# A change to a kernel

A Trainium2 kernel in raw Bass. Each change is traced through the code before it is run; then its result is given, and at the end why.

## The inputs

From the reference program:

~~~python
kernel_name = 'mk_xattn_ffn_d1_seqx_r4_a8d2b6'
~~~

The reference program's inputs, by name, type and shape:

~~~text
x: float32 [16, 256, 256]
ctx_1024: float32 [16, 77, 256]
L0_xattn_w_q: float32 [256, 256]
L0_xattn_b_q: float32 [256]
L0_xattn_w_k: float32 [256, 256]
L0_xattn_b_k: float32 [256]
L0_xattn_w_v: float32 [256, 256]
L0_xattn_b_v: float32 [256]
L0_xattn_w_o: float32 [256, 256]
L0_xattn_b_o: float32 [256]
L0_ffn_router_w: float32 [256, 8]
L0_ffn_gate_w: float32 [8, 256, 1024]
L0_ffn_up_w: float32 [8, 256, 1024]
L0_ffn_down_w: float32 [8, 1024, 256]
~~~

## The kernel

This version passes the check below. Parts that the changes do not touch are left out, as marked.

~~~python
from contextlib import ExitStack
import numpy as np
import concourse.bass as bass
from concourse import mybir
from concourse.alu_op_type import AluOpType as ALU
F32 = mybir.dt.float32
F16 = mybir.dt.float16
I32 = mybir.dt.int32
U32 = mybir.dt.uint32
ACT = mybir.ActivationFunctionType
AX = mybir.AxisListType
P = 128
B, S, D = 16, 256, 256
KS = 77
H, DK = 16, 16
E, F = 8, 1024
T = B * S
KC = D // P
NT = S // P
FC = F // P
HG = 4
UNITS = NT * H // HG
VW = DK + 1
EPS = 1e-5
WS = 32.0
S_SCALE = 1.0 / (WS * WS * 4.0)
H_DOWN = 1.0 / 256.0
TS = 256
TILE = P
LEAST = 4
PAD = LEAST * TILE
TILES = 2 * T // TILE + LEAST * E
REGION = T + PAD
RW = D + E + 1
WCOLS = 3 * KC * F
PIECE = 512
PIECES = WCOLS // PIECE
EARLY_AT = (2, 6)
FIRST_WEIGHTS = (1, 2, 0)
PIECES_AT = (0, 3, 6, 9, 12)
PREPARING = 2
LOADING = 2
AHEAD = 3
HELD_FROM = 11
STEPS = 2
FS = FC // STEPS
RSQRT_SEED = 0x5F3759DF
LN_STEPS = 1 + 3 + 9 + 1
LOW_ON_ACT = (0, 1, 2, 3, 4, 5, 6)
ROUTE = 3
STAGES = 6
SCATTER = NT * 16
CHUNKS = 12
HEADS = P // DK
SPREAD = HEADS * 16
BY_SP = 5
class At:
    def __init__(self, plus, reg=None, times=0):
        self.plus, self.reg, self.times = plus, reg, times
    def __add__(self, n):
        return At(self.plus + n, self.reg, self.times)
    def __sub__(self, n):
        return self + (-n)
    def value(self, per, k=0):
        n = per * self.plus + k
        return n if self.reg is None else self.reg * (per * self.times) + n
def after(eng, sem, value):
    if not isinstance(value, int) or value > 0:
        eng.wait_ge(sem, value)
def apart(eng, passed):
    eng.sem_inc(passed, 1)
def build(nc, x, ctx_t, w_q, b_q, w_k, b_k, w_v, b_v, w_o, b_o, router_w, gate_w, up_w, down_w, out):
    rows_dram = nc.dram_tensor("expert_rows", (E * REGION, RW), F32, kind="Internal").ap()
    x_tiles = x.rearrange("(b t p) d -> b p t d", t=NT, p=P)
    out_tiles = out[0:T, :].rearrange("(b t p) d -> b p t d", t=NT, p=P)
    with ExitStack() as stack:
        def sb(name, shape, dt=F32):
            return stack.enter_context(nc.sbuf_tensor(name, shape, dt))
        def bank(name):
            return stack.enter_context(nc.psum_tensor(name, [P, 512], F32))
        def sem(name):
            return stack.enter_context(nc.semaphore(name))
        ident = sb("ident", [P, P])
        ident16 = sb("ident16", [P, P], F16)
        before = sb("before", [P, P], F16)
# ... lines 86 to 103 left out
        bv32 = sb("bv32", [KS, D])
# ... lines 105 to 121 left out
        cx_hi = sb("cx_hi", [P, KC, KS], F16)
        cx_lo = sb("cx_lo", [P, KC, KS], F16)
        k_full = sb("k_full", [P, KC, KS])
        v_full = sb("v_full", [KS, D])
# ... lines 126 to 178 left out
        ps_att, ps_a, ps_r, ps_c = banks[4:8]
# ... lines 180 to 185 left out
        ps_y = banks[4]
        ps_xt = ps_a[:, 0:KC * TILE].bitcast(F16).rearrange("p (c l s) -> p c l s", c=KC, l=2)
        passed = sem("passed")
        w_in = [sem(f"w_in{n}") for n in range(4)]
# ... lines 190 to 192 left out
        w_hi_ready = sem("w_hi_ready")
        w_lo_ready = sem("w_lo_ready")
        bias_ready = sem("bias_ready")
        const_base = sem("const_base")
# ... lines 197 to 204 left out
        q_made = sem("q_made")
        q_hi_ready = sem("q_hi_ready")
        q_lo_ready = sem("q_lo_ready")
        cx_hi_ready = sem("cx_hi_ready")
        cx_lo_ready = sem("cx_lo_ready")
        kv_made = sem("kv_made")
        kv_full = sem("kv_full")
        k_part = sem("k_part")
        v_part = sem("v_part")
        kd_ready = sem("kd_ready")
        kd_clear = sem("kd_clear")
        zero_set = sem("zero_set")
        s_made = sem("s_made")
        max_ready = sem("max_ready")
        shifted = sem("shifted")
        exp_ready = sem("exp_ready")
        p_turned = sem("p_turned")
        pt_hi_ready = sem("pt_hi_ready")
        p_rest = sem("p_rest")
        lo_by_act = sem("lo_by_act")
        lo_by_dve = sem("lo_by_dve")
        pv_made = sem("pv_made")
        inv_ready = sem("inv_ready")
        att_ready = sem("att_ready")
        at_turned = sem("at_turned")
# ... lines 230 to 280 left out
        def load_expert(eng, e):
            for m, w in enumerate((gate_w, up_w)):
                eng.dma_start(e_stage[:, m * KC * F:(m + 1) * KC * F].rearrange("p (c f) -> p c f", c=KC),
                              w[bass.ds(e, 1), :, :].rearrange("a (c p) f -> p (a c) f", p=P)).then_inc(e_in, 16)
            eng.dma_start(e_stage[:, 2 * KC * F:].rearrange("p (c d) -> p c d", c=FC),
                          down_w[bass.ds(e, 1), :, :].rearrange("a (c p) d -> p (a c) d", p=P)).then_inc(e_in, 16)
        def chunk_of_second(eng, n):
            m, k = divmod(n, CHUNKS // 3)
            cols = slice(n * PIECE, (n + 1) * PIECE)
            if m < 2:
                c, half = divmod(k, 2)
                eng.dma_start(e_stage[:, cols], (gate_w, up_w)[m][1, c * P:(c + 1) * P, half * PIECE:(half + 1) * PIECE]).then_inc(e1_in, 16)
            else:
                rows_of = PIECE // D * P
                eng.dma_start(e_stage[:, cols].rearrange("p (c d) -> p c d", d=D),
                              down_w[1, k * rows_of:(k + 1) * rows_of, :].rearrange("(c p) d -> p c d", p=P)).then_inc(e1_in, 16)
        def landed(eng, j, plus=0):
            for half in scattered:
                after(eng, half, j.value(SCATTER, plus))
        def rows_at(j):
            return 2 if j.reg is None and j.plus == B - 1 else j.plus % 2
        def spread_key(eng, par, h):
            own = slice(h * DK, (h + 1) * DK)
            eng.dma_start(k_diag[own, par, :, :, h, :], k_parts[own]).then_inc(kd_ready, 16)
        def batches(eng, body, last_rounds):
            for first in range(STAGES):
                body(*[At(first - stage) if first >= stage else None for stage in range(STAGES)])
            with eng.Fori(0, (B - STAGES) // 2) as k:
                for odd in range(2):
                    body(*[At(STAGES + odd - stage, k, 2) for stage in range(STAGES)])
            for first in range(B, B + 2):
                body(*[At(first - stage) if first - stage < B else None for stage in range(STAGES)])
            last_rounds(At(B - 1), At(B - 2), At(B - 3))
        def early_pieces(n):
            first, end = EARLY_AT
            per = PIECES // (end - first)
            if n and n.reg is None and first <= n.plus < end:
                return range((n.plus - first) * per, (n.plus - first + 1) * per)
            return ()
        def is_first(j):
            return bool(j) and j.reg is None and j.plus == 0
        def ps_x(j):
            return ps_c if is_first(j) else ps_a
        def unit(c, b, a, u):
            at, v = (c, u + UNITS) if u < 0 else (b, u) if u < UNITS else (a, u - UNITS)
            return (at, v) if at else None
        def low_done(eng, i, u):
            back, v = divmod(u, UNITS)
            on_act = v in LOW_ON_ACT
            done = [w for w in range(v + 1) if (w in LOW_ON_ACT) == on_act]
            per = len(LOW_ON_ACT) if on_act else UNITS - len(LOW_ON_ACT)
            after(eng, lo_by_act if on_act else lo_by_dve, i.value(per, per * back + len(done)))
        def of_act(u):
            return len([w for w in LOW_ON_ACT if w <= u])
        def pieces_at(j, s):
            n = j * STEPS + s
            return range(PIECES_AT[n], PIECES_AT[n + 1])
        def tile_count(eng, e):
            least = LEAST if e else AHEAD + LOADING
            return eng.value_load(tiles_i[0:1, e:e + 1], min_val=least, max_val=T // TILE)
        @block.sync
        def _(sp):
            weights = (w_q, w_k, w_v, w_o)
            def load_weight(n):
                sp.dma_start(w_stage[:, n, :, :], weights[n].rearrange("(c p) e -> p c e", p=P)).then_inc(w_in[n], 16)
# ... lines 346 to 350 left out
            sp.dma_start(bk[:], b_k).then_inc(r_in, 16)
            sp.dma_start(bv[:], b_v.partition_broadcast(KS)).then_inc(r_in, 16)
            sp.dma_start(bo[:], b_o.partition_broadcast(1)).then_inc(r_in, 16)
            sp.dma_start(r_stage[:], router_w.rearrange("(c p) e -> p c e", p=P)).then_inc(r_in, 16)
            load_weight(3)
            sp.dma_start(xres[:], x_tiles[0]).then_inc(xres_in, 16)
            def load_a(j):
                after(sp, xn_ready, j.value(NT))
                sp.dma_start(xin[:], x_tiles[bass.ds(j.value(1), 1)].rearrange("a p t d -> p (a t) d")).then_inc(x_in, 16)
                after(sp, cx_lo_ready, j.value(1))
                sp.dma_start(cx[:], ctx_t[bass.ds(j.value(1), 1)].rearrange("a (c p) k -> p (a c) k", p=P)).then_inc(cx_in, 16)
            def store_c(j):
                after(sp, x2_ready, j.value(1, 1))
                sp.dma_start(out_tiles[bass.ds(j.value(1), 1)].rearrange("a p t d -> p (a t) d"), x2[:]).then_inc(x2_out, 16)
            def load_c(j):
                after(sp, x2_ready, j.value(1))
                sp.dma_start(xres[:], x_tiles[bass.ds(j.value(1), 1)].rearrange("a p t d -> p (a t) d")).then_inc(xres_in, 16)
            def spread_keys(j, heads=range(HEADS)):
                after(sp, k_part, j.value(2, 2))
                apart(sp, passed)
                after(sp, s_made, j.value(UNITS, -UNITS))
                apart(sp, passed)
                for h in heads:
                    spread_key(sp, j.plus % 2, h)
            def round_of(j):
                load_a(j)
                spread_keys(j - 1)
                store_c(j - 3)
                load_c(j - 2)
# ... lines 380 to 390 left out
            def load_second(chunks):
                for n in chunks:
                    after(sp, e1_in, 16 * n)
                    chunk_of_second(sp, n)
            def load_rows(g):
                after(sp, raw_free, g)
                sp.dma_start(raw[:], rows_dram[g * TILE:(g + 1) * TILE, :]).then_inc(raw_in, 16)
# ... lines 398 to 412 left out
            def pad_expert(e):
                at = sp.value_load(pad_i[0:1, e:e + 1], min_val=0, max_val=E * REGION - PAD)
                sp.dma_start(rows_dram[bass.ds(at, PAD), :].rearrange("(s p) w -> p s w", p=P),
                             pads[:]).then_inc(pad_out, 16)
# ... lines 417 to 444 left out
        def _(pe):
            def three(dst, a_hi, a_lo, b_hi, b_lo, chunks, ends=True):
                for c in range(chunks):
                    pe.matmul(dst, a_hi(c), b_hi(c), start=c == 0, stop=False)
                    pe.matmul(dst, a_hi(c), b_lo(c), start=False, stop=False)
                    mm = pe.matmul(dst, a_lo(c), b_hi(c), start=False, stop=ends and c == chunks - 1)
                return mm
            def first_use(j, sem, value):
                if j.reg is None and j.plus == 0:
                    pe.wait_ge(sem, value)
            def turn_x(j):
                after(pe, xn_ready, j.value(NT, NT))
                if not is_first(j):
                    after(pe, kv_full, j.value(KC + 1, KC + 1))
                for t in range(NT):
                    for c in range(KC):
                        mm = pe.transpose(ps_x(j)[:, c * S + t * P:c * S + (t + 1) * P], xn[:, t, c * P:(c + 1) * P], ident[:])
                mm.then_inc(xt_turned, 1)
            def project_kv(j):
                after(pe, cx_lo_ready, j.value(1, 1))
                after(pe, q_lo_ready, j.value(KC))
                after(pe, kv_full, j.value(KC + 1))
                first_use(j, w_lo_ready, 2)
                for m in range(KC):
                    three(ps_a[:, m * KS:(m + 1) * KS],
                          lambda c: w_hi[:, 1, c, m * P:(m + 1) * P], lambda c: w_lo[:, 1, c, m * P:(m + 1) * P],
                          lambda c: cx_hi[:, c, :], lambda c: cx_lo[:, c, :], KC)
                three(ps_a[0:KS, KC * KS:KC * KS + D], lambda c: cx_hi[:, c, :], lambda c: cx_lo[:, c, :],
                      lambda c: w_hi[:, 2, c, :], lambda c: w_lo[:, 2, c, :], KC).then_inc(kv_made, 1)
            def project_q(j):
                after(pe, xt_lo_ready, j.value(1, 1))
                first_use(j, w_lo_ready, 3)
                for m in range(KC):
                    mm = three(ps_x(j)[:, m * S:(m + 1) * S],
                               lambda c: w_hi[:, 0, c, m * P:(m + 1) * P], lambda c: w_lo[:, 0, c, m * P:(m + 1) * P],
                               lambda c: xt_hi[:, c, :], lambda c: xt_lo[:, c, :], KC)
                mm.then_inc(q_made, 1)
            def score(i, par, u):
                t, v = divmod(u, UNITS // NT)
                m, half = divmod(v, 2)
                if u == 0:
                    after(pe, q_lo_ready, i.value(KC, KC))
                    after(pe, kd_ready, i.value(SPREAD, SPREAD))
                after(pe, shifted, i.value(UNITS, u - 1))
                keys = [k_diag[:, par, l, m, half * HG:(half + 1) * HG, :].rearrange("p h k -> p (h k)") for l in range(2)]
                three(ps_score[u % 2][:, 0:HG * KS],
                      lambda c: q_hi[:, par, m, t * P:(t + 1) * P], lambda c: q_lo[:, par, m, t * P:(t + 1) * P],
                      lambda c: keys[0], lambda c: keys[1], 1).then_inc(s_made, 1)
            def turn_probs(i, u):
                after(pe, exp_ready, i.value(UNITS, u + 1))
                low_done(pe, i, u - 2)
                for h in range(HG):
                    mm = pe.matmul(ps_probs[u % 2][0:KS, h * P:(h + 1) * P], probs[:, u % 2, h, :], ident[:], is_transpose=True,
                                   start=h == 0, stop=h == HG - 1)
                mm.then_inc(p_turned, 1)
            def take_high(i, u):
                after(pe, pt_hi_ready, i.value(UNITS, u + 1))
                pe.matmul(ps_probs[u % 2][0:KS, :], minus16[0:KS, 0:KS], pt_hi[:, u % 2, :],
                          start=False, stop=True, skip_group_check=True).then_inc(p_rest, 1)
            def weigh_values(i, par, u):
# ... lines 505 to 510 left out
                for g in range(HG):
                    h = v * HG + g
                    mm = three(ps_att[:, h * VW:(h + 1) * VW],
                               lambda c: pt_hi[:, u % 2, g * P:(g + 1) * P], lambda c: pt_lo[:, u % 2, g * P:(g + 1) * P],
                               lambda c: v_parts[:, par, 0, h, :], lambda c: v_parts[:, par, 1, h, :], 1)
                mm.then_inc(pv_made, 1)
            def turn_att(j):
                after(pe, att_ready, j.value(NT, NT))
                after(pe, x2_ready, j.value(1))
                for t in range(NT):
                    for c in range(KC):
                        mm = pe.transpose(ps_c[:, c * S + t * P:c * S + (t + 1) * P], att[:, t, c * P:(c + 1) * P], ident[:])
                mm.then_inc(at_turned, 1)
            def project_o(j):
                after(pe, at_lo_ready, j.value(1, 1))
                first_use(j, w_lo_ready, 4)
                first_use(j, bo_ready, 5)
                for t in range(NT):
                    mm = three(ps_c[:, t * D:(t + 1) * D],
                               lambda c: at_hi[:, c, t * P:(t + 1) * P], lambda c: at_lo[:, c, t * P:(t + 1) * P],
                               lambda c: w_hi[:, 3, c, :], lambda c: w_lo[:, 3, c, :], KC, False)
                    mm = pe.matmul(ps_c[:, t * D:(t + 1) * D], row_ones[:], bo_parts[:], start=False, stop=True)
                mm.then_inc(o_made, 1)
            def turn_x2(r, par):
                after(pe, row_ready, r.value(2, 2))
                after(pe, slots_ready, r.value(1))
                parts = rows[:, par, :, 0:D].bitcast(F16)
                for c in range(KC):
                    for l in range(2):
                        for t in range(NT):
                            mm = pe.transpose(ps_x2t[:, c, l, t * P:(t + 1) * P],
                                              parts[:, t, l * D + c * P:l * D + (c + 1) * P], ident16[:])
                mm.then_inc(x2_turned, 1)
            def router(r):
                after(pe, x2t_ready, r.value(1, 1))
                first_use(r, w_lo_ready, 5)
                for t in range(NT):
                    mm = three(ps_logits[:, t, :],
                               lambda c: x2t[:, c, 0, t * P:(t + 1) * P], lambda c: x2t[:, c, 1, t * P:(t + 1) * P],
                               lambda c: r_hi[:, c, :], lambda c: r_lo[:, c, :], KC)
                mm.then_inc(logits_made, 1)
            def ranks(r):
                after(pe, both_ready, r.value(1, 1))
                pe.matmul(ps_ranks[0], before[:], both16[:, 0, :], start=True, stop=True)
                pe.matmul(ps_ranks[1], before[:], both16[:, 1, :], start=True, stop=False)
                pe.matmul(ps_ranks[1], ones16[:], both16[:, 0, :], start=False, stop=True)
                pe.matmul(ps_ranks[2], ones16[:], both16[:, 0, :], start=True, stop=False)
                pe.matmul(ps_ranks[2], ones16[:], both16[:, 1, :], start=False, stop=True).then_inc(ranks_made, 1)
            pe.wait_ge(const_ready, 9)
            def body(n, a, b, c, r, z):
                extra = {0: [(z, ranks)],
                         1: [(not is_first(a) and a, turn_x), (c, turn_att)],
                         2: [(a, project_q)],
                         6: [(is_first(n) and n, turn_x)],
                         3: [(c, project_o)],
                         4: [(r, lambda r: turn_x2(r, r.plus % 2))],
                         5: [(r, router)],
                         7: [(n, project_kv)]}
                for u in range(UNITS):
                    if at := unit(c, b, a, u + 2):
                        score(at[0], at[0].plus % 2, at[1])
                    if (at := unit(c, b, a, u - 1)) and at[1] in LOW_ON_ACT:
                        take_high(*at)
                    if at := unit(c, b, a, u - 2):
                        weigh_values(at[0], at[0].plus % 2, at[1])
                    if b:
                        turn_probs(b, u)
                    for at, stage in extra.get(u, []):
                        if at:
                            stage(at)
            def turn_rows(g):
                pe.wait_ge(raw_in, g * 16 + 16)
                parts = raw[:, 0:D].bitcast(F16)
                for c in range(KC):
                    for l in range(2):
                        mm = pe.transpose(ps_xt[:, c, l, :], parts[:, l * D + c * P:l * D + (c + 1) * P], ident16[:])
                mm.then_inc(xg_turned, 1)
            def gate_up(g, parity, s, part=range(FS)):
                if s == 0 and part[0] == 0:
                    pe.wait_ge(xg_ready, g + 1)
                for k in part:
                    f = s * FS + k
                    for m, dst in ((0, ps_gate[s]), (1, ps_up[s])):
                        at = lambda c: m * KC * F + c * F + f * P
                        mm = three(dst[:, k * TILE:(k + 1) * TILE],
                                   lambda c: e_hi[:, parity, at(c):at(c) + P], lambda c: e_lo[:, parity, at(c):at(c) + P],
                                   lambda c: xg[:, c, 0, :], lambda c: xg[:, c, 1, :], KC)
                if part[-1] == FS - 1:
                    mm.then_inc(gu_made, 1)
            def down(g, parity, s, back=0, part=range(FS)):
                pe.wait_ge(h_lo_ready, g * STEPS + (s + 1 - back * STEPS))
                if s == 0 and part[0] == 0:
                    after(pe, y_ready, g)
                for k in part:
                    f = s * FS + k
                    at = 2 * KC * F + f * D
                    pe.matmul(ps_y[:, 0:D], h_hi[:, f, :], e_hi[:, parity, at:at + D], start=f == 0, stop=False)
                    pe.matmul(ps_y[:, 0:D], h_hi[:, f, :], e_lo[:, parity, at:at + D], start=False, stop=False)
                    mm = pe.matmul(ps_y[:, 0:D], h_lo[:, f, :], e_hi[:, parity, at:at + D], start=False, stop=f == FC - 1)
                if s == STEPS - 1 and part[-1] == FS - 1:
                    mm.then_inc(y_made, 1)
            def tile(g, parity, parity_before, follows, goes_on):
                gate_up(g, parity, 0)
                if follows:
                    down(g, parity_before, 1, 1)
                if goes_on:
                    turn_rows(g + 1)
                gate_up(g, parity, 1)
                down(g, parity, 0)
# ... lines 620 to 674 left out
        def _(act):
            def split_weight(n):
                act.wait_ge(w_in[n], 16)
                act.activation(w_hi[:, n, :, :], w_stage[:, n, :, :], ACT.Copy, scale=WS).then_inc(w_hi_ready, 1)
            def split_later():
                split_weight(3)
                act.wait_ge(r_in, 80)
                act.activation(r_hi[:], r_stage[:], ACT.Copy, scale=WS).then_inc(w_hi_ready, 1)
                act.wait_ge(bias_ready, 6)
            def clear_keys(par):
                act.wait_ge(zero_set, 1)
                act.activation(k_diag[:, par].rearrange("p l c h k -> p (l c h k)"),
                               zero[:].broadcast_to([P, 2 * KC * HEADS * KS]), ACT.Copy).then_inc(kd_clear, 1)
            def spread_half():
                act.wait_ge(kd_clear, 1)
                act.wait_ge(k_part, 2)
                for h in range(BY_SP, HEADS):
                    spread_key(act, 0, h)
# ... lines 693 to 695 left out
            def split_x(j):
                after(act, xt_turned, j.value(1, 1))
                after(act, q_made, j.value(1))
                act.activation(xt_hi[:].rearrange("p c s -> p (c s)"), ps_x(j)[:], ACT.Copy).then_inc(xt_hi_ready, 1)
            def split_q(j, par):
                after(act, q_made, j.value(1, 1))
                after(act, s_made, j.value(UNITS, -UNITS))
                for m in range(KC):
                    act.activation(q_hi[:, par, m, :], ps_x(j)[:, m * S:(m + 1) * S], ACT.Identity,
                                   bias=bq32[:, m:m + 1]).then_inc(q_hi_ready, 1)
            def exponentials(i, u):
                after(act, shifted, i.value(UNITS, u + 1))
                act.activation(probs[:, u % 2, :, :], probs[:, u % 2, :, :], ACT.Exp, scale=S_SCALE).then_inc(exp_ready, 1)
            def split_probs(i, u):
                after(act, p_turned, i.value(UNITS, u + 1))
                after(act, pv_made, i.value(UNITS, u - 1))
                act.activation(pt_hi[:, u % 2, :], ps_probs[u % 2][0:KS, :], ACT.Copy).then_inc(pt_hi_ready, 1)
            def split_att(j):
                after(act, at_turned, j.value(1, 1))
                after(act, o_made, j.value(1))
                act.activation(at_hi[:].rearrange("p c s -> p (c s)"), ps_c[:], ACT.Copy).then_inc(at_hi_ready, 1)
            def copy_x2(r):
                after(act, x2_turned, r.value(1, 1))
                act.activation(x2t[:].rearrange("p c l s -> p (c l s)"), ps_x2t[:].rearrange("p c l s -> p (c l s)"),
                               ACT.Copy).then_inc(x2t_ready, 1)
            def split_weights(e, parity, n):
                cols = slice(n * PIECE, (n + 1) * PIECE)
                act.activation(e_hi[:, parity, cols], e_stage[:, cols], ACT.Copy, scale=WS).then_inc(e_hi_ready, 1)
            def router_exp(r):
                after(act, shift_ready, r.value(1, 1))
                act.activation(expl[:], expl[:], ACT.Exp, scale=1.0 / WS).then_inc(expl_ready, 1)
            def low_probs(i, u):
                after(act, p_rest, i.value(len(LOW_ON_ACT), of_act(u)))
                act.activation(pt_lo[:, u % 2, :], ps_probs[u % 2][0:KS, :], ACT.Copy).then_inc(lo_by_act, 1)
            def norm(j, which, src, dst, used, per, ready, m):
                after(act, ln, m.value(LN_STEPS, LN_STEPS))
                after(act, used, j.value(per))
                for t in range(NT):
                    at = which * NT + t
                    act.activation(dst[:, t, :], src[:, t, :], ACT.Identity, bias=ln_bias[:, at:at + 1],
                                   scale=ln_rstd[:, at:at + 1]).then_inc(ready, 1)
# ... lines 737 to 758 left out
            def silu(g, s):
                act.wait_ge(gu_made, g * STEPS + (s + 1))
                act.activation(g_act[:, s, :], ps_gate[s][:], ACT.Silu, scale=1.0 / WS).then_inc(silu_ready, 1)
            def high_h(g, s):
                act.wait_ge(h_ready, g * STEPS + (s + 1))
                act.activation(h_hi[:, s * FS:(s + 1) * FS, :].rearrange("p f t -> p (f t)"), h_full[:, s, :],
                               ACT.Copy).then_inc(h_hi_ready, 1)
            def silu_step(g, s):
                silu(g, s)
                high_h(g, s)
            def fetch(k, function):
                after(act, seeded, k)
                act.activation(seed[:], ident[0:1, 0:1], function).then_inc(seeded, 1)
# ... lines 772 to 796 left out
            for e in range(E):
                n = tile_count(act, e)
                prepare = LOADING + PREPARING if e + 1 < E else 0
                for j in range(0 if e else AHEAD, prepare):
                    if e and j == LOADING:
                        act.wait_ge(e_in, 48 * (e + 1))
                    for s in range(STEPS):
                        silu_step(j if e == 0 else act.snap(first + j), s)
                        if j >= LOADING:
                            for piece in pieces_at(j - LOADING, s):
# ... lines 807 to 816 left out
        def _(dve):
            def twos(ap):
                return ap.unsqueeze(2)
            def low_weight(k, n):
                dve.wait_ge(w_hi_ready, k)
                dve.scalar_tensor_tensor(w_lo[:, n, :, :].rearrange("p c e -> p (c e)"),
                                         w_stage[:, n, :, :].rearrange("p c e -> p (c e)"), WS,
                                         w_hi[:, n, :, :].rearrange("p c e -> p (c e)"), ALU.mult, ALU.subtract).then_inc(w_lo_ready, 1)
            def prepare():
                dve.memset(ln_mv[:], 0.0).then_inc(bias_ready, 1)
                dve.memset(bo_parts[:], 0.0).then_inc(bo_ready, 1)
                dve.memset(row_ones[:], WS).then_inc(bo_ready, 1)
                dve.wait_ge(bias_ready, 1)
            def prepare_first(n0):
                for k, n in enumerate(FIRST_WEIGHTS):
                    low_weight(k + 1, n)
                low_x(n0)
                dve.wait_ge(const_ready, 9)
                dve.tensor_copy(expert_f[:], expert_i[:]).then_inc(bias_ready, 1)
                dve.tensor_copy(next_row[:], region_i[:]).then_inc(bias_ready, 1)
                dve.wait_ge(r_in, 80)
                for full, scaled in ((bq, bq32), (bk, bk32), (bv, bv32)):
                    dve.tensor_scalar(scaled[:], full[:], WS, None, ALU.mult).then_inc(bias_ready, 1)
                dve.tensor_scalar(bo_wide[:], bo[:], WS, None, ALU.mult).then_inc(bo_ready, 1)
                dve.wait_ge(bias_ready, 6)
            def prepare_later():
                dve.wait_ge(bo_ready, 3)
                dve.tensor_copy(bo_parts[0:1, :], bo_wide[:]).then_inc(bo_ready, 1)
                dve.wait_ge(bo_ready, 4)
                dve.tensor_tensor(bo_parts[2 * DK:2 * DK + 1, :], bo_wide[:], bo_parts[0:1, :], ALU.subtract).then_inc(bo_ready, 1)
                low_weight(4, 3)
                dve.wait_ge(w_hi_ready, 5)
                dve.scalar_tensor_tensor(r_lo[:], r_stage[:], WS, r_hi[:], ALU.mult, ALU.subtract).then_inc(w_lo_ready, 1)
            def sum_x(j, which, src, come, per, ready):
                after(dve, come, j.value(per, per))
                for t in range(NT):
                    ins = dve.bn_stats(ln_stats[:, which * NT + t, :], src[:, t, :])
                ins.then_inc(ready, 1)
            def statistics(m, n, c):
                cols = slice(0 if n else NT, 2 * NT if c else NT)
                var, tmp, rstd, bias, mv = ln_var[:, cols], ln_tmp[:, cols], ln_rstd[:, cols], ln_bias[:, cols], ln_mv[:, cols, :]
                done = 0
                def step(ins):
                    nonlocal done
                    ins.then_inc(ln, 1)
                    done += 1
                def settle():
                    after(dve, ln, m.value(LN_STEPS, done))
# ... lines 865 to 873 left out
                settle()
                step(dve.tensor_scalar(var, mv[:, :, 1], EPS, None, ALU.add))
                yield
                settle()
# ... lines 878 to 882 left out
                if c:
                    after(dve, x2n_ready, c.value(NT))
                step(dve.tensor_scalar(rstd.bitcast(I32), tmp.bitcast(I32), -1.0, float(RSQRT_SEED), ALU.mult, ALU.add))
                for _ in range(3):
                    yield
# ... lines 888 to 891 left out
                    step(dve.scalar_tensor_tensor(tmp, tmp, -0.5, var, ALU.mult, ALU.mult))
                    yield
                    settle()
                    step(dve.scalar_tensor_tensor(rstd, tmp, 1.5, rstd, ALU.add, ALU.mult))
                yield
                settle()
                step(dve.scalar_tensor_tensor(bias, mv[:, :, 0], -1.0, rstd, ALU.mult, ALU.mult))
                assert done == LN_STEPS
            def low_x(j):
                after(dve, xt_hi_ready, j.value(1, 1))
                dve.tensor_tensor(xt_lo[:].rearrange("p c s -> p (c s)"), ps_x(j)[:], xt_hi[:].rearrange("p c s -> p (c s)"),
                                  ALU.subtract).then_inc(xt_lo_ready, 1)
            def full_kv(j):
                after(dve, kv_made, j.value(1, 1))
                after(dve, k_part, j.value(2))
                after(dve, v_part, j.value(2))
                for m in range(KC):
                    dve.tensor_scalar(k_full[:, m, :], ps_a[:, m * KS:(m + 1) * KS], bk32[:, m:m + 1], None,
                                      ALU.add).then_inc(kv_full, 1)
                dve.tensor_tensor(v_full[:], ps_a[0:KS, KC * KS:KC * KS + D], bv32[:], ALU.add).then_inc(kv_full, 1)
            def high_rows(r, par):
                after(dve, x2n_ready, r.value(NT, NT))
                if par < 2:
                    landed(dve, r, -SCATTER)
                dve.tensor_copy(rows[:, par, :, 0:D].bitcast(F16)[:, :, 0:D], x2n[:]).then_inc(row_hi_ready, 1)
            def low_q(j, par):
                after(dve, q_hi_ready, j.value(KC, KC))
                for m in range(KC):
                    dve.scalar_tensor_tensor(q_lo[:, par, m, :], ps_x(j)[:, m * S:(m + 1) * S], bq32[:, m:m + 1],
                                             q_hi[:, par, m, :], ALU.add, ALU.subtract).then_inc(q_lo_ready, 1)
            def scores(u):
                return ps_score[u % 2][:, 0:HG * KS].rearrange("p (h k) -> p h k", h=HG)
            def maximum(i, u):
                after(dve, s_made, i.value(UNITS, u + 1))
                dve.tensor_reduce(row_max[:, u % 2, :], scores(u), AX.X, ALU.max).then_inc(max_ready, 1)
            def shift(i, u):
                after(dve, max_ready, i.value(UNITS, u + 1))
                after(dve, p_turned, i.value(UNITS, u - 1))
                dve.tensor_tensor(probs[:, u % 2, :, :], scores(u), twos(row_max[:, u % 2, :]).broadcast_to([P, HG, KS]),
                                  ALU.subtract).then_inc(shifted, 1)
            def low_probs(i, u):
                after(dve, pt_hi_ready, i.value(UNITS, u + 1))
                dve.tensor_tensor(pt_lo[:, u % 2, :], ps_probs[u % 2][0:KS, :], pt_hi[:, u % 2, :],
                                  ALU.subtract).then_inc(lo_by_dve, 1)
            def normalize(i, t):
                heads = ps_att[:, 0:H * VW].rearrange("p (h w) -> p h w", h=H)
                after(dve, pv_made, i.value(UNITS, (t + 1) * UNITS // NT))
                dve.reciprocal(inv_sum[:], heads[:, :, DK]).then_inc(inv_ready, 1)
                after(dve, inv_ready, i.value(NT, t + 1))
                after(dve, at_turned, i.value(1))
                dve.tensor_tensor(att[:, t, :].rearrange("p (h w) -> p h w", h=H), heads[:, :, 0:DK],
                                  twos(inv_sum[:]).broadcast_to([P, H, DK]), ALU.mult).then_inc(att_ready, 1)
            def low_att(j):
                after(dve, at_hi_ready, j.value(1, 1))
                dve.tensor_tensor(at_lo[:].rearrange("p c s -> p (c s)"), ps_c[:], at_hi[:].rearrange("p c s -> p (c s)"),
                                  ALU.subtract).then_inc(at_lo_ready, 1)
            def residual(j):
                after(dve, o_made, j.value(1, 1))
                after(dve, xres_in, j.value(16, 16))
                after(dve, x2_out, j.value(16))
                after(dve, x2n_ready, j.value(NT))
                dve.scalar_tensor_tensor(x2[:].rearrange("p t d -> p (t d)"), ps_c[:], 1.0 / (WS * WS),
                                         xres[:].rearrange("p t d -> p (t d)"), ALU.mult, ALU.add).then_inc(x2_ready, 1)
            def wide(ap):
                return ap.unsqueeze(2).broadcast_to([P, NT, E])
            def route_top(r):
                done = 0
                def step(ins):
                    nonlocal done
                    ins.then_inc(route, 1)
                    done += 1
                def settle():
                    after(dve, route, r.value(ROUTE, done))
# ... lines 965 to 981 left out
                settle()
                dve.tensor_tensor(both16[:], pick[:, :, 0, :], pick[:, :, 1, :], ALU.add).then_inc(both_ready, 1)
            def combine_weights(r, par):
                after(dve, expl_ready, r.value(1, 1))
                done = 0
                def step(ins):
                    nonlocal done
                    ins.then_inc(route_w, 1)
                    done += 1
# ... lines 991 to 1008 left out
                def step(ins):
                    nonlocal done
                    ins.then_inc(route_s, 1)
                    done += 1
                def settle():
                    after(dve, route_s, r.value(4, done))
# ... lines 1015 to 1027 left out
            def low_weights(e, parity, n):
                cols = slice(n * PIECE, (n + 1) * PIECE)
                dve.wait_ge(e_hi_ready, e * PIECES + (n + 1))
                dve.scalar_tensor_tensor(e_lo[:, parity, cols], e_stage[:, cols], WS, e_hi[:, parity, cols],
                                         ALU.mult, ALU.subtract).then_inc(e_lo_ready, 1)
# ... lines 1033 to 1035 left out
                def between():
                    for chain in under_way:
                        next(chain, None)
                def finish(chain):
                    for _ in chain:
                        pass
                def start(chain):
                    under_way.append(chain)
# ... lines 1044 to 1102 left out
            def make_tables():
                dve.wait_ge(slots_ready, B)
                done = 0
                def step(ins):
                    nonlocal done
                    ins.then_inc(counted, 1)
                    done += 1
                    dve.wait_ge(counted, done)
# ... lines 1111 to 1116 left out
                dve.tensor_copy(pad_i[:], next_row[0:1, :]).then_inc(tables_ready, 1)
                dve.tensor_scalar(rest_i[:], tiles_f[:, E - 1:E], -1.0, None, ALU.add).then_inc(tables_ready, 1)
            def take_rows(g):
                dve.wait_ge(xg_turned, g + 1)
                after(dve, gu_made, g * STEPS)
                dve.tensor_copy(xg[:], ps_xt).then_inc(xg_ready, 1)
                after(dve, tail_kept, g)
                dve.tensor_copy(tail_in[:], raw[:, D:RW]).then_inc(raw_free, 1)
            def keep_tail(g):
                dve.wait_ge(raw_free, g + 1)
                after(dve, meta_ready, g * 2)
                dve.tensor_copy(tail[:], tail_in[:]).then_inc(tail_kept, 1)
            def finish(g, e):
                dve.wait_ge(added, g * 16)
                dve.wait_ge(tail_kept, g)
                dve.tensor_copy(tok_row[:], tail[:, E:E + 1].bitcast(U32)).then_inc(meta_ready, 1)
                dve.tensor_copy(w_row[:], tail[:, e:e + 1]).then_inc(meta_ready, 1)
                dve.wait_ge(meta_ready, g * 2)
                dve.wait_ge(y_made, g)
                dve.tensor_scalar(y_sb[:], ps_y[:, 0:D], w_row[:], 8.0 / WS, ALU.mult, ALU.mult).then_inc(y_ready, 1)
            def combine(g, s):
                dve.wait_ge(silu_ready, g * STEPS + (s + 1))
                dve.scalar_tensor_tensor(h_full[:, s, :], ps_up[s][:], H_DOWN, g_act[:, s, :],
                                         ALU.mult, ALU.mult).then_inc(h_ready, 1)
            def low_h(g, s):
                dve.wait_ge(h_hi_ready, g * STEPS + (s + 1))
                dve.tensor_tensor(h_lo[:, s * FS:(s + 1) * FS, :].rearrange("p f t -> p (f t)"), h_full[:, s, :],
                                  h_hi[:, s * FS:(s + 1) * FS, :].rearrange("p f t -> p (f t)"), ALU.subtract).then_inc(h_lo_ready, 1)
# ... lines 1145 to 1159 left out
                def run(*chains):
                    left = list(chains)
                    while left:
                        left = [chain for chain in left if next(chain, False) is None]
# ... lines 1164 to 1230 left out
        def _(pool):
# ... lines 1232 to 1254 left out
            def write_pads():
                pool.wait_ge(const_ready, 9)
                pool.wait_ge(ones_set, 4)
                pool.dma_start(rows_dram[0:AHEAD * TILE, :].rearrange("(s p) w -> p s w", p=P), pads[:, 0:AHEAD, :]).then_inc(pad_ahead, 16)
                pool.dma_start(out[T:T + TS, :].rearrange("(s p) d -> p s d", p=P), pads[:, 0:TS // P, 0:D]).then_inc(added, 16)
            def split_expert(pieces):
                pool.wait_ge(e_in, 48)
                for n in pieces:
                    cols = slice(n * PIECE, (n + 1) * PIECE)
                    pool.tensor_scalar(e_stage[:, cols], e_stage[:, cols], WS, None, ALU.mult).then_inc(e_scaled, 1)
                    pool.wait_ge(e_scaled, n + 1)
                    pool.tensor_copy(e_hi[:, 0, cols], e_stage[:, cols]).then_inc(e_hi_ready, 1)
                    pool.wait_ge(e_hi_ready, n + 1)
                    pool.tensor_tensor(e_lo[:, 0, cols], e_stage[:, cols], e_hi[:, 0, cols], ALU.subtract).then_inc(e_lo_ready, 1)
            def split_cx(j):
                after(pool, cx_in, j.value(16, 16))
                after(pool, kv_made, j.value(1))
                apart(pool, passed)
                pool.tensor_copy(cx_hi[:], cx[:]).then_inc(cx_hi_ready, 1)
                after(pool, cx_hi_ready, j.value(1, 1))
                pool.tensor_tensor(cx_lo[:], cx[:], cx_hi[:], ALU.subtract).then_inc(cx_lo_ready, 1)
            def split_kv(j, par):
                after(pool, kv_full, j.value(KC + 1, KC + 1))
                after(pool, kd_ready, j.value(SPREAD))
                apart(pool, passed)
                pool.tensor_copy(k_parts[:, 0, :, :], k_full[:]).then_inc(k_part, 1)
                after(pool, k_part, j.value(2, 1))
                pool.tensor_tensor(k_parts[:, 1, :, :], k_full[:], k_parts[:, 0, :, :], ALU.subtract).then_inc(k_part, 1)
                after(pool, pv_made, j.value(UNITS, -UNITS))
                v_heads = v_full[:].rearrange("k (h w) -> k h w", h=H)
                apart(pool, passed)
                pool.tensor_copy(v_parts[:, par, 0, :, 0:DK], v_heads).then_inc(v_part, 1)
                after(pool, v_part, j.value(2, 1))
                pool.tensor_tensor(v_parts[:, par, 1, :, 0:DK], v_heads, v_parts[:, par, 0, :, 0:DK], ALU.subtract).then_inc(v_part, 1)
            def make_rows(j, par):
                if par < 2:
                    landed(pool, j, -SCATTER)
                parts = rows[:, par, :, 0:D].bitcast(F16)
                apart(pool, passed)
                pool.tensor_copy(rows[:, par, :, RW - 1].bitcast(I32), token_i[:]).then_inc(row_ready, 1)
                after(pool, row_hi_ready, j.value(1, 1))
                after(pool, row_ready, j.value(2, 1))
                pool.tensor_tensor(parts[:, :, D:2 * D], x2n[:], parts[:, :, 0:D], ALU.subtract).then_inc(row_ready, 1)
                pool.tensor_scalar(token_i[:], token_i[:], float(S), None, ALU.add).then_inc(token_ready, 1)
                after(pool, token_ready, j.value(1, 1))
            def scatter(r, par, apart_by, part=range(2 * NT)):
                if r.reg is None and r.plus == 0:
                    pool.wait_ge(pad_ahead, 16)
                after(pool, row_ready, r.value(2, 2))
# ... lines 1304 to 1314 left out
            def body(n, a, b, c, r, z):
# ... lines 1316 to 1326 left out
                if pieces := early_pieces(n):
                    split_expert(pieces)
            def add(g):
                pool.wait_ge(added, g * 16 + 16)
                pool.wait_ge(y_ready, g + 1)
                apart(pool, passed)
                pool.indirect_dma_start(out, bass.IndirectOffsetOnAxis(tok_row[:], 0),
                                        y_sb[:], None, compute_op=ALU.add).then_inc(added, 16)
            def last_rounds(c, r, z):
                make_rows(r, rows_at(r))
                scatter(z, rows_at(z), 2)
                scatter(r, rows_at(r), 2, range(0, 1))
                make_rows(c, rows_at(c))
                scatter(r, rows_at(r), 2, range(1, 4))
                pool.wait_ge(x2_out, 16 * B)
                add(0)
                scatter(c, rows_at(c), 0)
# ... lines 1344 to 1350 left out
def kernel(**inputs):
# ... lines 1352 to 1368 left out
    args = [nc.dram_tensor(n, a.shape, mybir.dt.from_np(a.dtype), kind="ExternalInput").ap() for n, a in arrays.items()]
    args.append(nc.dram_tensor("out_0", (T + TS, D), F32, kind="ExternalOutput").ap())
# ... lines 1371 to 1374 left out
~~~

## The check

Each version is built for the chip and then run in the instruction-level simulator with its race detector on. The run must end, and the outputs must be finite and agree with the reference within bounds. A version can fail by a data race, a semaphore race, a deadlock, NaN or inf, wrong values, a read of memory that it has not written, or a refusal by the build. The simulator fills memory that was never written with NaN and refuses most reads of bytes that still belong to an earlier tile.

## Change 1, to the kernel above

~~~diff
--- before.py
+++ after.py
@@ -53,7 +53,7 @@
 CHUNKS = 12
 HEADS = P // DK
 SPREAD = HEADS * 16
-BY_SP = 5
+BY_SP = 4
 class At:
     def __init__(self, plus, reg=None, times=0):
         self.plus, self.reg, self.times = plus, reg, times
@@ -214,6 +214,7 @@
         kd_ready = sem("kd_ready")
         kd_clear = sem("kd_clear")
         zero_set = sem("zero_set")
+        k_first = sem("k_first")
         s_made = sem("s_made")
         max_ready = sem("max_ready")
         shifted = sem("shifted")
@@ -319,6 +320,8 @@
             return ()
         def is_first(j):
             return bool(j) and j.reg is None and j.plus == 0
+        def ps_v(j):
+            return ps_r[0:KS, 0:D] if is_first(j) else ps_a[0:KS, KC * KS:KC * KS + D]
         def ps_x(j):
             return ps_c if is_first(j) else ps_a
         def unit(c, b, a, u):
@@ -460,16 +463,20 @@
                     for c in range(KC):
                         mm = pe.transpose(ps_x(j)[:, c * S + t * P:c * S + (t + 1) * P], xn[:, t, c * P:(c + 1) * P], ident[:])
                 mm.then_inc(xt_turned, 1)
-            def project_kv(j):
+            def project_k(j):
                 after(pe, cx_lo_ready, j.value(1, 1))
                 after(pe, q_lo_ready, j.value(KC))
                 after(pe, kv_full, j.value(KC + 1))
-                first_use(j, w_lo_ready, 2)
+                first_use(j, w_lo_ready, 1)
                 for m in range(KC):
-                    three(ps_a[:, m * KS:(m + 1) * KS],
+                    mm = three(ps_a[:, m * KS:(m + 1) * KS],
                           lambda c: w_hi[:, 1, c, m * P:(m + 1) * P], lambda c: w_lo[:, 1, c, m * P:(m + 1) * P],
                           lambda c: cx_hi[:, c, :], lambda c: cx_lo[:, c, :], KC)
-                three(ps_a[0:KS, KC * KS:KC * KS + D], lambda c: cx_hi[:, c, :], lambda c: cx_lo[:, c, :],
+                if is_first(j):
+                    mm.then_inc(k_first, 1)
+            def project_v(j):
+                first_use(j, w_lo_ready, 2)
+                three(ps_v(j), lambda c: cx_hi[:, c, :], lambda c: cx_lo[:, c, :],
                       lambda c: w_hi[:, 2, c, :], lambda c: w_lo[:, 2, c, :], KC).then_inc(kv_made, 1)
             def project_q(j):
                 after(pe, xt_lo_ready, j.value(1, 1))
@@ -561,11 +568,10 @@
                 extra = {0: [(z, ranks)],
                          1: [(not is_first(a) and a, turn_x), (c, turn_att)],
                          2: [(a, project_q)],
-                         6: [(is_first(n) and n, turn_x)],
                          3: [(c, project_o)],
                          4: [(r, lambda r: turn_x2(r, r.plus % 2))],
                          5: [(r, router)],
-                         7: [(n, project_kv)]}
+                         7: [(n, project_k), (is_first(n) and n, turn_x), (n, project_v)]}
                 for u in range(UNITS):
                     if at := unit(c, b, a, u + 2):
                         score(at[0], at[0].plus % 2, at[1])
@@ -830,7 +836,6 @@
             def prepare_first(n0):
                 for k, n in enumerate(FIRST_WEIGHTS):
                     low_weight(k + 1, n)
-                low_x(n0)
                 dve.wait_ge(const_ready, 9)
                 dve.tensor_copy(expert_f[:], expert_i[:]).then_inc(bias_ready, 1)
                 dve.tensor_copy(next_row[:], region_i[:]).then_inc(bias_ready, 1)
@@ -839,6 +844,8 @@
                     dve.tensor_scalar(scaled[:], full[:], WS, None, ALU.mult).then_inc(bias_ready, 1)
                 dve.tensor_scalar(bo_wide[:], bo[:], WS, None, ALU.mult).then_inc(bo_ready, 1)
                 dve.wait_ge(bias_ready, 6)
+                full_k(n0)
+                low_x(n0)
             def prepare_later():
                 dve.wait_ge(bo_ready, 3)
                 dve.tensor_copy(bo_parts[0:1, :], bo_wide[:]).then_inc(bo_ready, 1)
@@ -901,14 +908,19 @@
                 after(dve, xt_hi_ready, j.value(1, 1))
                 dve.tensor_tensor(xt_lo[:].rearrange("p c s -> p (c s)"), ps_x(j)[:], xt_hi[:].rearrange("p c s -> p (c s)"),
                                   ALU.subtract).then_inc(xt_lo_ready, 1)
-            def full_kv(j):
-                after(dve, kv_made, j.value(1, 1))
+            def full_k(j):
+                if is_first(j):
+                    dve.wait_ge(k_first, 1)
                 after(dve, k_part, j.value(2))
-                after(dve, v_part, j.value(2))
                 for m in range(KC):
                     dve.tensor_scalar(k_full[:, m, :], ps_a[:, m * KS:(m + 1) * KS], bk32[:, m:m + 1], None,
                                       ALU.add).then_inc(kv_full, 1)
-                dve.tensor_tensor(v_full[:], ps_a[0:KS, KC * KS:KC * KS + D], bv32[:], ALU.add).then_inc(kv_full, 1)
+            def full_kv(j):
+                after(dve, kv_made, j.value(1, 1))
+                if not is_first(j):
+                    full_k(j)
+                after(dve, v_part, j.value(2))
+                dve.tensor_tensor(v_full[:], ps_v(j), bv32[:], ALU.add).then_inc(kv_full, 1)
             def high_rows(r, par):
                 after(dve, x2n_ready, r.value(NT, NT))
                 if par < 2:
@@ -1274,12 +1286,14 @@
                 after(pool, cx_hi_ready, j.value(1, 1))
                 pool.tensor_tensor(cx_lo[:], cx[:], cx_hi[:], ALU.subtract).then_inc(cx_lo_ready, 1)
             def split_kv(j, par):
-                after(pool, kv_full, j.value(KC + 1, KC + 1))
+                after(pool, kv_full, j.value(KC + 1, KC if is_first(j) else KC + 1))
                 after(pool, kd_ready, j.value(SPREAD))
                 apart(pool, passed)
                 pool.tensor_copy(k_parts[:, 0, :, :], k_full[:]).then_inc(k_part, 1)
                 after(pool, k_part, j.value(2, 1))
                 pool.tensor_tensor(k_parts[:, 1, :, :], k_full[:], k_parts[:, 0, :, :], ALU.subtract).then_inc(k_part, 1)
+                if is_first(j):
+                    pool.wait_ge(kv_full, KC + 1)
                 after(pool, pv_made, j.value(UNITS, -UNITS))
                 v_heads = v_full[:].rearrange("k (h w) -> k h w", h=H)
                 apart(pool, passed)
~~~

### Trace

1. Hunks in order.
- `BY_SP` 5 to 4: `spread_half` on ACT covers `range(BY_SP, HEADS)`; touches `kd_ready`, `k_diag`.
- New semaphore `k_first`.
- New `ps_v(j)`: `ps_r[0:KS, 0:D]` for batch 0, otherwise the old `ps_a[0:KS, KC*KS:KC*KS+D]`.
- `project_kv` splits into `project_k` (waits `w_lo_ready` 1, increments `k_first` for batch 0) and `project_v` (waits `w_lo_ready` 2, increments `kv_made`).
- PE `body`: the first `turn_x` moves from unit 6 to unit 7, between `project_k` and `project_v`.
- DVE `prepare_first`: `low_x(n0)` moves to the end, after a new `full_k(n0)`.
- `full_kv` splits; the K part is skipped for batch 0; V is read from `ps_v(j)`.
- POOL `split_kv`: batch 0 waits `kv_full` >= 2 for K, then >= 3 for V.

2. `BY_SP`. HEADS = 8 and SPREAD = 128. ACT now issues heads 4..7, adding 64 to `kd_ready`. Does SP issue heads 0..3? The SP call for batch 0 is in left-out lines 380 to 390. `BY_SP` is used in the printed code only by ACT, and `spread_keys` has a `heads` parameter, so its name points to `range(BY_SP)`; that gives 64 + 64 = 128, the value `score` awaits. No printed line contradicts that sum.

3. PE order in round 0 (n = At(0), a, b, c, r, z = None). `unit(None, None, None, ·)` returns None, so only unit 7 acts: `project_k`, `turn_x`, `project_v`. Are the weakened weight waits sufficient? `FIRST_WEIGHTS = (1, 2, 0)`, and `low_weight(k + 1, n)` increments `w_lo_ready` once each: value 1 means `w_lo[:, 1]`, value 2 adds `w_lo[:, 2]`. `project_k` reads index 1 and `project_v` index 2. `low_weight` waits `w_hi_ready` first, so the high halves are covered by the chain. Both operands are ready at their waits.

4. Cycle check in round 0. DVE runs: low weights, biases, `dve.wait_ge(bias_ready, 6)`, `full_k` (waits `k_first` 1), `low_x` (waits `xt_hi_ready` 1). PE `project_k(0)` needs `cx_lo_ready` 1 from POOL `split_cx(0)`, whose waits are `cx_in` 16, `kv_made` 0 (skipped) and POOL's own `cx_hi_ready` 1, plus `w_lo_ready` 1, already issued by DVE. So `k_first` arrives without further DVE work. `turn_x(0)` needs `xn_ready` 2. In the old order `low_x(n0)` already sat inside `prepare_first`, after `turn_x`, so the statistics behind `xn_ready` precede `prepare_first` on DVE or the old code would have hung; the ACT and DVE bodies are left out. `xt_hi_ready` follows from `split_x(0)`, which waits `xt_turned` 1 and `q_made` 0. One new dependency is that `xt_turned` now needs `cx_lo_ready`, so POOL `split_cx(0)` must not depend on `xt_turned`; its printed waits do not. `bias_ready` reaches 1 + 2 + 3 = 6 before `low_x`, as before. No cycle forms.

5. `ps_a` in round 0. PE writes columns 0..153; `k_first` is attached to the last matmul of `m = 1`. The Trainium skill, "PSUM — Partial Sum Buffer", states that matmuls start and complete in program order, so that increment covers all twelve matmuls. DVE `full_k(0)` then reads `ps_a[:, 0:77]` and `[:, 77:154]`. Could PE write the same bank meanwhile? `turn_x(0)` writes `ps_x(0) = ps_c`, and `project_v(0)` writes `ps_r`. With `ps_att, ps_a, ps_r, ps_c = banks[4:8]` these are banks 7 and 6, against bank 5. In round 1 `turn_x` is skipped for a = 0 and `project_q(0)` writes `ps_c`. The next write to `ps_a` is `project_k(1)`, behind `after(pe, kv_full, j.value(KC + 1))` = 3, which needs both K increments. Bank 5 has one user at a time.

6. `full_k(0)` operands. `bk32` is written by DVE before `dve.wait_ge(bias_ready, 6)`, which now precedes the read on the same engine. `after(dve, k_part, 0)` is skipped; `k_full` has no earlier reader. One PSUM input and an SBUF pointer scalar on DVE are the old operands.

7. `ps_r` for V of batch 0. The output is 77 partitions by 256 fp32, 1 KiB, within one bank; the first matmul carries `start=True`, so stale bits are cleared. DVE reads it behind `after(dve, kv_made, j.value(1, 1))` = 1. Who next touches bank 6? The views `ps_x2t`, `ps_logits`, `ps_ranks`, `ps_score` and `ps_probs` are defined in left-out lines. Whatever aliases bank 6, PE's later writes matter. Those of stages r and z start in round 4, after `project_k(1)` in round 1 unit 7, which waits `kv_full` >= 3; the third increment is the read of `ps_v(0)`. The earlier PE writes are `project_q(0)` into `ps_c` and `score(0, ·, 0)` in round 1 unit 6 (u + 2 = 8 maps to (a, 0)). That `score` waits only `q_lo_ready` 2 and `kd_ready` 128. With `banks[4:8]` taken by four named banks, `ps_score` and `ps_probs` with two entries each fit banks 0..3; no printed line puts them in bank 6. The V read is ordered before every printed candidate for a `ps_r` write.

8. `kv_full` counts. Batch 0: `full_k` gives 1, 2; `full_kv(0)` gives 3. Batch 1: 4, 5, 6. Batch 15: 48. All increments come from DVE, whose queue is strict FIFO per the same page. POOL waits 2 then 3 for batch 0, 6 for batch 1 (`j.value(3, 3)`), and inside the `Fori` loop `is_first` is false, so the old formula stands. Value 2 can be met only by the two K writes, value 3 only with V. `v_full` is read after `pool.wait_ge(kv_full, KC + 1)`.

9. Steady state. For j >= 1, `full_kv` waits `kv_made` j + 1, then `k_part` 2j, writes K, waits `v_part` 2j, writes V. Moving the `v_part` wait after the K writes is harmless, since it guards only `v_full`. On PE, `project_k` then `project_v` reproduce the old sequence in `ps_a`; `(is_first(n) and n, turn_x)` is False and skipped. In `project_v`, `cx_hi` and `cx_lo` are covered by the `cx_lo_ready` wait earlier in the queue, and `split_cx(j+1)` still waits `kv_made`, incremented after the last read of them.

10. Earlier spread. `k_part` 2 can now arrive before `kv_made` 1. `spread_half` still waits `kd_clear` 1 and `k_part` 2; for batch 0 SP's `spread_keys` waits `k_part` only, with its `kd_clear` wait in left-out lines and untouched. `score` reads `v_parts` not at all; `weigh_values` has its waits left out and unchanged. `project_k(1)` no longer follows anything new. `low_x(0)` reads `ps_c` behind `xt_hi_ready` 1, and `project_q(0)` overwrites it behind `xt_lo_ready` 1, as before.

11. Weighing. No printed line yields a race, a cycle or a count mismatch. The riskiest new accesses are DVE's early read of `ps_a` in `full_k(n0)`, closed by `dve.wait_ge(k_first, 1)` with V diverted to `ps_r`, and the read of `ps_r`, closed by `after(pe, kv_full, j.value(KC + 1))` in `project_k(1)`. Residual doubt lies in the unseen aliases of bank 6 and the SP head range. The version is expected to pass.

Verdict before the run: it passes the check (chance of passing: 82 in 100).

### Result

The version passed the check.

## Why change 1 passed

A near version failed with a data race:

~~~text
PsumBankConflict: PSUM bank conflict (core 0): DVE READ(bank5) and the earlier PE WRITE(bank5) both use PSUM bank 5, partitions 0-31, and nothing orders them: the earlier instruction is PE instruction #22 and engine DVE is only synchronized with PE instructions through #12.
Prior Instruction I-693 :  PE Matmult out=[dt.float32@bank5_set+154:[[512, 77], [1, 256]]] in=[dt.float16@w_hi_set+1280:[[2048, 128], [1, 256]], dt.float16@cx_lo_set+77:[[154, 128], [1, 77]]] start_tensor_calc=False stop_tensor_calc=True tile_size=(128, 128) tile_position=(0, 0)  update:S[kv_made]++1
[cut]
~~~

From that version to this one:

~~~diff
--- before.py
+++ after.py
@@ -321,4 +321,6 @@
         def is_first(j):
             return bool(j) and j.reg is None and j.plus == 0
+        def ps_v(j):
+            return ps_r[0:KS, 0:D] if is_first(j) else ps_a[0:KS, KC * KS:KC * KS + D]
         def ps_x(j):
             return ps_c if is_first(j) else ps_a
@@ -475,5 +477,5 @@
             def project_v(j):
                 first_use(j, w_lo_ready, 2)
-                three(ps_a[0:KS, KC * KS:KC * KS + D], lambda c: cx_hi[:, c, :], lambda c: cx_lo[:, c, :],
+                three(ps_v(j), lambda c: cx_hi[:, c, :], lambda c: cx_lo[:, c, :],
                       lambda c: w_hi[:, 2, c, :], lambda c: w_lo[:, 2, c, :], KC).then_inc(kv_made, 1)
             def project_q(j):
@@ -919,5 +921,5 @@
                     full_k(j)
                 after(dve, v_part, j.value(2))
-                dve.tensor_tensor(v_full[:], ps_a[0:KS, KC * KS:KC * KS + D], bv32[:], ALU.add).then_inc(kv_full, 1)
+                dve.tensor_tensor(v_full[:], ps_v(j), bv32[:], ALU.add).then_inc(kv_full, 1)
             def high_rows(r, par):
                 after(dve, x2n_ready, r.value(NT, NT))
~~~

The exposed place is the early read of `ps_a` for batch 0. `full_k(n0)` starts after `dve.wait_ge(k_first, 1)`, and `k_first` sits on the last of the 12 K matmuls (2 blocks × 2 chunks × 3). PE does not stop there: after `turn_x` it runs `project_v`, with nothing that waits for DVE's read.

The near version left V in `ps_a[0:KS, KC * KS:KC * KS + D]`. Its message shows the consequence: a PE matmul with `out=bank5_set+154`, 77 partitions by 256 columns, carrying `kv_made++1`, is PE instruction #22, while DVE is synchronized only through #12. The count fits: 12 K matmuls, 4 transposes, 6 V matmuls make 22. The DVE instruction is cut from the message; among the printed lines only the `full_k(n0)` reads of bank 5 stand behind `k_first` alone, since the V read waits `kv_made`. K occupies columns 0..153 and V 154..409, so the columns are disjoint.

The deciding rule is in the Trainium skill, "PSUM — Partial Sum Buffer": two engines on one bank and 32-partition quadrant collide even at different addresses, and the message applies the same rule. In the kernel before the change both regions shared bank 5 safely, because `full_kv` waited on `kv_made` before any read. Here `ps_v(j)` sends batch 0's V to `ps_r`, bank 6, and later batches call `full_k(j)` only after `after(dve, kv_made, j.value(1, 1))`.

On a chip. No chip run of this version is shown, and a pass in the simulator leaves that open.

The trace in hindsight. Step 5 decided it: bank 5 read behind `k_first`, with V diverted to bank 6 and the transposes in bank 7. Step 7 is false in "The earlier PE writes are `project_q(0)` into `ps_c` and `score(0, ·, 0)` in round 1 unit 6": `project_q(0)` at unit 2, and `score` for unit 0 at u = 6 and unit 1 at u = 7 (u + 2 = 9), all precede `project_k(1)`. Step 4 is false in "before `low_x`, as before": in the old order `low_x(n0)` stood ahead of five of the six `bias_ready` increments, so only the total of 6 is unchanged. Steps 2, 4, 7 and 10 rested on left-out lines: the SP head range, the engine bodies, the aliases of bank 6, the `kd_clear` wait. The pass settles these doubts for the simulator: `kd_ready` was met and no conflict was reported in bank 6.

To carry over. When a change lets a reader start on part of a PSUM bank through an earlier semaphore, list every matmul that follows that increment on the PE queue and check that none writes the same bank and quadrant, even at other columns, before the read is awaited.
